# A change to a kernel

A Trainium2 kernel in Tile for eight cores. Each change is traced through the code before it is run; then its result is given, and at the end why.

## The inputs

From the reference program:

~~~python
kernel_name = 'mk_seq_postln_d1_jaxref_r8_bf8921'
_drawn_inputs = setup_float32
def setup_float32(seed: int=0):
    np.random.seed(seed)
    _w = jnp.asarray
    def _L0_attn_setup():
        import jax, jax.numpy as jnp
        import numpy as np
        DIM = 128
        HEADS = 16
        DIM_HEAD = 64
        key = jax.random.key(0)
        ks = jax.random.split(key, 6)
        inner = HEADS * DIM_HEAD
        s = lambda fan_in: 1.0 / np.sqrt(fan_in)
        return {'x': jax.random.normal(ks[0], (4, 512, DIM), dtype=jnp.float32), 'W_qkv': jax.random.normal(ks[1], (DIM, inner * 3), dtype=jnp.float32) * s(DIM), 'W_f': jax.random.normal(ks[2], (DIM_HEAD, DIM_HEAD), dtype=jnp.float32) * s(DIM_HEAD), 'b_f': jax.random.normal(ks[3], (DIM_HEAD,), dtype=jnp.float32) * 0.01, 'W_out': jax.random.normal(ks[4], (inner, DIM), dtype=jnp.float32) * s(inner), 'b_out': jax.random.normal(ks[5], (DIM,), dtype=jnp.float32) * 0.01}
    _L0_attn_in = _L0_attn_setup()
    def _L0_ffn_setup():
        import jax, jax.numpy as jnp
        import numpy as np
        NUM_EXPERTS = 8
        TOP_K = 2
        key = jax.random.key(0)
        ks = jax.random.split(key, 6)
        B, S, D, F = (2, 256, 128, 512)
        E = NUM_EXPERTS
        sd = 1.0 / np.sqrt(D)
        sf = 1.0 / np.sqrt(F)
        return {'x': jax.random.normal(ks[0], (B, S, D), dtype=jnp.float32), 'gate_w': jax.random.normal(ks[1], (E, D), dtype=jnp.float32) * sd, 'w1': jax.random.uniform(ks[2], (F, E, D), dtype=jnp.float32, minval=-sd, maxval=sd), 'b1': jax.random.uniform(ks[3], (E, F), dtype=jnp.float32, minval=-sd, maxval=sd), 'w2': jax.random.uniform(ks[4], (D, E, F), dtype=jnp.float32, minval=-sf, maxval=sf), 'b2': jax.random.uniform(ks[5], (E, D), dtype=jnp.float32, minval=-sf, maxval=sf)}
    _L0_ffn_in = _L0_ffn_setup()
    _d = {'L0_attn_x': _L0_attn_in['x'], 'L0_attn_W_qkv': _L0_attn_in['W_qkv'], 'L0_attn_W_f': _L0_attn_in['W_f'], 'L0_attn_b_f': _L0_attn_in['b_f'], 'L0_attn_W_out': _L0_attn_in['W_out'], 'L0_attn_b_out': _L0_attn_in['b_out'], 'L0_ffn_gate_w': _L0_ffn_in['gate_w'], 'L0_ffn_w1': _L0_ffn_in['w1'], 'L0_ffn_b1': _L0_ffn_in['b1'], 'L0_ffn_w2': _L0_ffn_in['w2'], 'L0_ffn_b2': _L0_ffn_in['b2']}
    _x0 = _d['L0_attn_x']
    _d['L0_attn_x'] = jax.random.normal(jax.random.fold_in(jax.random.key(0), 1), (8, 512, 128), dtype=_x0.dtype)
    del _x0
    return _d
def setup_float32(seed=0):
    import zlib
    import numpy as np
    out = dict(_drawn_inputs(seed))
    spreads = {}
    factors = {'L0_attn_b_f': 8.0, 'L0_attn_b_out': 4.464, 'L0_ffn_b1': 7.025, 'L0_ffn_b2': 4.959}
    for name, (base, spread) in spreads.items():
        noise = np.random.default_rng([zlib.crc32(name.encode()), seed]).standard_normal(out[name].shape)
        drawn = base * np.exp(spread * noise) if base else spread * noise
        out[name] = jnp.asarray(drawn.astype(out[name].dtype))
    for name, factor in factors.items():
        out[name] = (out[name] * factor).astype(out[name].dtype)
    return out
def setup_inputs():
    return {k: jnp.asarray(v).astype(jnp.bfloat16) for k, v in setup_float32(0).items()}
~~~

## The kernel

This version passes the check below.

~~~python
import concourse.bass as bass
from concourse import mybir
from concourse.masks import make_identity
from collections import deque
from contextlib import ExitStack
F32 = mybir.dt.float32
BF = mybir.dt.bfloat16
A = mybir.ActivationFunctionType
ALU = mybir.AluOpType
AX = mybir.AxisListType
def input_shard_spec():
    return {"L0_attn_x": (("core_a", "core_b", "hbm"), None, None)}
def kernel(tc, ins, outs):
    nc = tc.nc
    x = ins["L0_attn_x"]
    wqkv = ins["L0_attn_W_qkv"]
    wf = ins["L0_attn_W_f"]
    bfv = ins["L0_attn_b_f"]
    wo = ins["L0_attn_W_out"]
    bo = ins["L0_attn_b_out"]
    gw = ins["L0_ffn_gate_w"]
    w1 = ins["L0_ffn_w1"]
    b1 = ins["L0_ffn_b1"]
    w2 = ins["L0_ffn_w2"]
    b2 = ins["L0_ffn_b2"]
    out = outs[0]
    ET = mybir.EngineType
    with ExitStack() as st:
        cp = st.enter_context(tc.sbuf_pool(name="const", bufs=1))
        wk = st.enter_context(tc.sbuf_pool(name="work", bufs=3))
        sm = st.enter_context(tc.sbuf_pool(name="small", bufs=2))
        pa = st.enter_context(tc.psum_pool(name="pa", bufs=2))
        pb = st.enter_context(tc.psum_pool(name="pb", bufs=4))
        def C(shape, dt, name):
            return cp.tile(shape, dt, name=name)
        def PA():
            return pa.tile([128, 1024], F32, name="pat", tag="a")
        def PB():
            return pb.tile([128, 512], F32, name="pbt", tag="b")
        xtm = C([128, 4, 128], BF, "xtm")
        xT = C([128, 4, 128], BF, "xT")
        wqkT = C([128, 16, 128], BF, "wqkT")
        wf2 = C([128, 64], BF, "wf2")
        w1n = C([128, 4, 8, 128], BF, "w1n")
        w1s = C([128, 8, 4, 128], BF, "w1s")
        wv = C([128, 1024], BF, "wv")
        wos = C([128, 8, 128], BF, "wos")
        w2T = C([128, 32, 128], BF, "w2T")
        w1T = C([128, 4096], BF, "w1T")
        brep = C([128, 128], BF, "brep")
        nb = C([128, 64], BF, "nb")
        bcol = C([128, 1], F32, "bcol")
        b512 = C([128, 1], F32, "b512")
        borep = C([128, 128], BF, "borep")
        b2p = C([128, 128], BF, "b2p")
        bgp = C([128, 128], BF, "bgp")
        bgs = C([128, 128], BF, "bgs")
        gwT = C([128, 8], BF, "gwT")
        cst = C([128, 128], BF, "cst")
        ones = C([128, 1], BF, "ones")
        ident = C([128, 128], BF, "ident")
        warm = C([128, 8], F32, "warm")
        wrm = C([128, 128], BF, "wrm")
        sel = C([128, 2], F32, "sel")
        mh = C([128, 4], F32, "mh")
        rec = C([128, 64], BF, "rec")
        xs1 = C([128, 128], F32, "xs1")
        xs2 = C([128, 128], F32, "xs2")
        xsum = C([128, 128], BF, "xsum")
        kvT = C([128, 8, 128], BF, "kvT")
        x1m = C([128, 4, 129], BF, "x1m")
        gatep = C([128, 4, 128], BF, "gatep")
        wqf = C([128, 2048], BF, "wqf")
        kp = C([128, 4, 1024], BF, "kp")
        qp = C([128, 8, 512], BF, "qp")
        qs = C([128, 8, 512], BF, "qs")
        Kd = C([128, 8, 2], BF, "Kd")
        gt = C([128, 1024], BF, "gt")
        rn = C([128, 64], F32, "rn")
        M = C([128, 8, 128], BF, "M")
        x1T = C([128, 4, 128], BF, "x1T")
        acc = C([128, 4, 128], F32, "acc")
        accb = C([128, 4, 128], F32, "accb")
        gate = C([128, 4, 8], F32, "gate")
        of = C([128, 4, 128], BF, "of")
        every = [C([128, 8, 128], BF, f"every{h}") for h in range(3)]
        every.append(C([64, 8, 2, 128], BF, "every3"))
        ms = st.enter_context(ExitStack())
        ms.enter_context(tc.manual_schedule(engines={ET.PE, ET.Activation, ET.DVE, ET.Pool, ET.SP}))
        nc.sync.dma_start(out=wqkT[:, 8:16, :], in_=wqkv[:, 1024:2048], transpose=True)
        nc.scalar.dma_start(out=wf2[:], in_=wf[:, :].unsqueeze(0).broadcast_to([2, 64, 64]))
        nc.scalar.dma_start(out=xtm[:, 0:3], in_=x[0, 0:384].rearrange("(p t) c -> p t c", t=3))
        nc.vector.memset(warm[:], 0.0)
        nc.scalar.activation(warm[:], warm[:], A.Gelu_apprx_tanh)
        nc.vector.memset(wrm[:], 0.0)
        nc.vector.memset(cst[:], 1.0 / 128)
        nc.vector.memset(ones[:], 1.0)
        nc.vector.memset(bgp[:], 0.0)
        nc.vector.memset(bgs[:], 0.0)
        nc.vector.memset(b2p[:], 0.0)
        nc.gpsimd.dma_start(out=brep[:], in_=bfv[:].unsqueeze(0).unsqueeze(0).broadcast_to([128, 2, 64]))
        nc.gpsimd.dma_start(out=xtm[:, 3], in_=x[0, 384:512].rearrange("(q r) c -> r q c", r=2))
        make_identity(nc, ident[:])
        nc.gpsimd.dma_start(out=bgp[0:32, :], in_=b1[:, :].rearrange("e (t f) -> (e t) f", f=128))
        nc.gpsimd.dma_start(out=bgp[32:40, :], in_=gw[:, :])
        nc.gpsimd.dma_start(out=borep[:], in_=bo[:].unsqueeze(0).broadcast_to([128, 128]))
        nc.gpsimd.dma_start(out=b2p[0:8, :], in_=b2[:, :])
        nc.sync.dma_start(out=wqkT[:, 0:8, :], in_=wqkv[:, 0:1024], transpose=True)
        w1r = w1[:, :, :].rearrange("(t p) e d -> p t e d", p=128)
        for h in range(2):
            nc.sync.dma_start(out=w1n[:, :, 4 * h:4 * h + 4, :], in_=w1r[:, :, 4 * h:4 * h + 4, :])
        nc.sync.dma_start(out=wv[:], in_=wqkv[:, 2048:3072])
        nc.sync.dma_start(out=wos[:], in_=wo[:, :].rearrange("(j p) c -> p j c", p=128))
        nc.vector.memset(sel[:], 0.0)
        nc.vector.memset(sel[0:64, 0:1], 1.0)
        nc.vector.memset(sel[64:128, 1:2], 1.0)
        nc.vector.memset(mh[:], -0.5)
        nc.vector.memset(kvT[:], 0.0)
        nc.vector.memset(x1m[:], 1.0)
        nc.vector.memset(gatep[:], 0.0)
        nc.gpsimd.tensor_tensor(xs1[:], xtm[:, 0], xtm[:, 1], ALU.add)
        nc.gpsimd.tensor_tensor(xs2[:], xtm[:, 2], xtm[:, 3], ALU.add)
        nc.gpsimd.tensor_tensor(xsum[:], xs1[:], xs2[:], ALU.add)
        pw = PB()
        for i in range(24):
            nc.tensor.matmul(pw[:, 0:128], wrm[:], wrm[:], start=True, stop=True)
        wqf4 = wqf[:].rearrange("p (g j r d) -> p g r j d", g=2, r=2, d=64)
        def fold(g, dst):
            for b in range(8):
                for r in range(2):
                    rs = slice(64 * r, 64 * r + 64)
                    nc.tensor.matmul(dst[r][:, b * 64:(b + 1) * 64], wqkT[rs, g * 8 + b, :], wf2[rs, :], start=True, stop=True)
        pfk = [PB(), PB()]
        fold(1, pfk)
        pxt = pb.tile([128, 4, 128], BF, name="pxt", tag="b")
        for t in range(4):
            nc.tensor.transpose(pxt[:, t], xtm[:, t], ident[:])
        pfk4 = [p[:].rearrange("p (j d) -> p j d", j=8) for p in pfk]
        nc.scalar.activation(wqf4[:, 1, 0, 0:4], pfk4[0][:, 0:4], A.Copy)
        nc.scalar.activation(wqf4[:, 1, 0, 4:8], pfk4[0][:, 4:8], A.Copy)
        nc.vector.tensor_copy(wqf4[:, 1, 1, 0:4], pfk4[1][:, 0:4])
        nc.vector.tensor_copy(xT[:], pxt[:])
        nc.vector.tensor_copy(wqf4[:, 1, 1, 4:8], pfk4[1][:, 4:8])
        xT2 = xT[:].rearrange("p t n -> p (t n)")
        nc.vector.tensor_scalar(nb[:], brep[:, 0:64], -1.0, None, ALU.mult)
        pbc = PB()
        nc.tensor.matmul(pbc[:, 0:1], brep[:], cst[:, 0:1], start=True, stop=True)
        nc.vector.tensor_copy(bcol[:], pbc[:, 0:1])
        pfq = PA()
        fold(0, [pfq[:, 0:512], pfq[:, 512:1024]])
        pfq4 = pfq[:].rearrange("p (r j d) -> p r j d", r=2, d=64)
        for hj in range(2):
            nc.scalar.activation(wqf4[:, 0, :, 4 * hj:4 * hj + 4], pfq4[:, :, 4 * hj:4 * hj + 4], A.Copy)
        nc.vector.tensor_copy(bgs[0:32, :], bgp[0:32, :])
        nc.vector.tensor_scalar(bgs[32:40, 1:128], bgp[32:40, 0:127], bgp[32:40, 127:128], None, ALU.subtract)
        nb8 = nb[:].unsqueeze(1).broadcast_to([128, 8, 64])
        def ksum(t):
            for j in range(8):
                nc.tensor.matmul(pks[:, 4 * j + t:4 * j + t + 1], kp[:, t, j * 128:(j + 1) * 128], ones[:], start=True, stop=True)
        def GT(t, gs=(0, 1)):
            for g in gs:
                nc.tensor.matmul(pG[g][:, 0:512], xtm[:, t], kp[:, t, g * 512:(g + 1) * 512], start=False, stop=(t == 3))
        def kq_k(i):
            t, g = divmod(i, 2)
            pk = PB()
            nc.tensor.matmul(pk[:], xT[:, t], wqf[:, 1024 + g * 512:1024 + (g + 1) * 512], start=True, stop=True)
            nc.vector.tensor_tensor(
                kp[:, t, g * 512:(g + 1) * 512].rearrange("p (h d) -> p h d", h=8),
                pk[:].rearrange("p (h d) -> p h d", h=8), nb8, ALU.max)
        def kq_q(j):
            pq = PB()
            nc.tensor.matmul(pq[:], wqf[:, j * 128:(j + 1) * 128], xT2, start=True, stop=True)
            nc.scalar.activation(qp[:, j], pq[:], A.Relu, bias=bcol[:, 0:1])
        kq_k(0)
        kq_k(1)
        kq_q(0)
        pbg = pa.tile([128, 128], BF, name="pbg", tag="a")
        nc.tensor.transpose(pbg[:], bgs[:], ident[:])
        nc.vector.tensor_copy(w1s[:, :, :, 0:1].rearrange("p e t o -> p (e t o)"), pbg[:, 0:32])
        nc.vector.tensor_copy(gwT[:], pbg[:, 32:40])
        pG = [PA(), PA()]
        pks = pG[1][:, 512:544]
        kq_k(2)
        kq_q(1)
        for g in range(2):
            nc.tensor.matmul(pG[g][:, 0:512].rearrange("p (h d) -> p h d", h=8), xsum[:],
                             brep[:, 0:64].unsqueeze(1).broadcast_to([128, 8, 64]), start=True, stop=False)
        for i in range(3, 8):
            kq_k(i)
            kq_q(i - 1)
            if i == 4:
                ksum(0)
        kq_q(7)
        w2f = w2[:, :, :].rearrange("d e f -> d (e f)")
        for q in range(4):
            e0_, e1_ = 2 * q, 2 * q + 2
            nc.gpsimd.tensor_tensor(
                w1s[:, e0_:e1_, :, 1:128].rearrange("p e t d -> p t e d"),
                w1n[:, :, e0_:e1_, 0:127],
                w1n[:, :, e0_:e1_, 127:128].broadcast_to([128, 4, 2, 127]),
                ALU.subtract,
            )
            nc.sync.dma_start(
                out=w1T[:, q * 1024:(q + 1) * 1024].rearrange("p (b f) -> p b f", f=128),
                in_=w1s[:, e0_:e1_].rearrange("p e t d -> p (e t d)"),
                transpose=True,
            )
            if q < 2:
                nc.sync.dma_start(out=w2T[:, q * 16:(q + 1) * 16, :], in_=w2f[:, q * 2048:(q + 1) * 2048], transpose=True)
        ksum(1)
        ksum(2)
        ksum(3)
        nc.vector.tensor_scalar(b512[:], bcol[:], 512.0, None, ALU.mult)
        ks1 = C([128, 8], F32, "ks1")
        nc.vector.reduce_sum(ks1[:], pks.rearrange("p (j t) -> p j t", t=4), axis=AX.X)
        nc.vector.scalar_tensor_tensor(
            Kd[:], ks1[:].unsqueeze(2).broadcast_to([128, 8, 2]), b512[:, 0:1],
            sel[:].unsqueeze(1).broadcast_to([128, 8, 2]), ALU.add, ALU.mult)
        for g in range(2):
            for t in range(4):
                GT(t, (g,))
            if g == 0:
                nc.scalar.activation(gt[:, 0:512], pG[0][:, 0:512], A.Copy)
            else:
                nc.vector.tensor_copy(gt[:, 512:1024], pG[1][:, 0:512])
        pkv = {}
        def kv_mm(g):
            pkv[g] = PB()
            for j in range(4):
                jj = 4 * g + j
                nc.tensor.matmul(pkv[g][:, j * 128:(j + 1) * 128], wv[:, jj * 128:(jj + 1) * 128], gt[:, jj * 128:(jj + 1) * 128], start=True, stop=True)
        def kv_ev(g):
            p3 = pkv[g][:].rearrange("p (j d) -> p j d", j=4)
            sl = slice(4 * g, 4 * g + 4)
            nc.scalar.activation(kvT[0:64, sl, 0:64], p3[0:64, :, 0:64], A.Copy)
            nc.scalar.activation(kvT[64:128, sl, 64:128], p3[64:128, :, 64:128], A.Copy)
        kv_mm(0)
        kv_ev(0)
        pn = PB()
        pn3 = pn[:, 0:64].rearrange("p (t h) -> p t h", t=4)
        for t in range(4):
            for j in range(8):
                nc.tensor.matmul(pn3[:, t, 2 * j:2 * j + 2], qp[:, j, t * 128:(t + 1) * 128], Kd[:, j], start=True, stop=True)
        nc.vector.tensor_scalar_add(rn[:], pn[:, 0:64], 1e-6)
        with nc.allow_low_precision(reason="bf16 matmul operand"):
            nc.vector.reciprocal(rec[:, 0:16], rn[:, 0:16])
            nc.vector.reciprocal(rec[:, 16:64], rn[:, 16:64])
        Mf = M[:].rearrange("p j c -> p (j c)")
        def M_mm(g):
            p = PB()
            for j in range(4):
                jj = 4 * g + j
                nc.tensor.matmul(p[:, j * 128:(j + 1) * 128], kvT[:, jj], wos[:, jj], start=True, stop=True)
            nc.scalar.activation(Mf[:, g * 512:(g + 1) * 512], p[:], A.Copy)
        pf = [None] * 4
        def bcast(t):
            p = pb.tile([128, 8, 128], BF, name="pbcst", tag="b")
            for j in range(8):
                for r in range(2):
                    c = t * 16 + 2 * j + r
                    nc.tensor.transpose(p[64 * r:64 * r + 64, j], rec[:, c:c + 1].broadcast_to([128, 64]), ident[:])
            tok = slice(t * 128, (t + 1) * 128)
            return lambda: nc.vector.tensor_tensor(qs[:, :, tok], qp[:, :, tok], p[:], ALU.mult)
        def final(t):
            p = PA() if t < 2 else PB()
            o = p[:, 0:128]
            pf[t] = o
            nc.tensor.matmul(o, xT[:, t], ident[:], start=True, stop=False)
            nc.tensor.matmul(o, cst[:], borep[:], start=False, stop=False)
            for j in range(8):
                nc.tensor.matmul(o, qs[:, j, t * 128:(t + 1) * 128], M[:, j], start=False, stop=(j == 7))
        mvs = {}
        def bn(key, src):
            bst = sm.tile([128, 6], F32, name="bst")
            nc.vector.bn_stats(bst[:], src)
            mvs[key] = bst
        def agg(key):
            bst = mvs.pop(key)
            mv = sm.tile([128, 2], F32, name="mv")
            ve = sm.tile([128, 1], F32, name="ve")
            rstd = sm.tile([128, 1], F32, name="rstd")
            nc.vector.bn_aggr(mv[:], bst[:])
            nc.vector.tensor_scalar_add(ve[:], mv[:, 1:2], 1e-5)
            nc.gpsimd.tensor_tensor(rstd[:], ve[:], mh[:, 0:1], ALU.pow)
            mvs[key] = (mv, rstd)
        def stats(key, src):
            bn(key, src)
            agg(key)
        def apply1(t):
            mv, rstd = mvs.pop(("a", t))
            nc.vector.tensor_scalar(x1m[:, t, 1:129], pf[t], mv[:, 0:1], rstd[:, 0:1], ALU.subtract, ALU.mult)
        pts = {}
        def trP(t):
            pts[t] = pt = pb.tile([128, 128], BF, name="pt", tag="b")
            nc.tensor.transpose(pt[:], x1m[:, t, 0:128], ident[:])
        def trC(t):
            nc.vector.tensor_copy(x1T[:, t], pts.pop(t)[:])
        def tr(t):
            trP(t)
            trC(t)
        kv_mm(1)
        kv_ev(1)
        M_mm(0)
        m0 = bcast(0)
        M_mm(1)
        m0()
        m1 = bcast(1)
        final(0)
        m1()
        m2 = bcast(2)
        bn(("a", 0), pf[0])
        final(1)
        agg(("a", 0))
        m2()
        m3 = bcast(3)
        bn(("a", 1), pf[1])
        apply1(0)
        tr(0)
        agg(("a", 1))
        m3()
        rt = {}
        def logits(hf):
            rt[hf] = pl = PB()
            for tt in range(2):
                nc.tensor.matmul(pl[:, tt * 8:(tt + 1) * 8], x1T[:, 2 * hf + tt], gwT[:], start=True, stop=True)
        def router(hf):
            ts = slice(2 * hf, 2 * hf + 2)
            S = [128, 2, 8]
            mx, z, mk, th, den, dr, ex = (sm.tile(S, F32, name=n) for n in ("mx", "z", "mk", "th", "den", "dr", "ex"))
            sme = sm.tile([128, 2], F32, name="sme")
            smr = sm.tile([128, 2], F32, name="smr")
            pl3 = rt[hf][:, 0:16].rearrange("p (t e) -> p t e", t=2)
            def s0():
                for tt in range(2):
                    nc.vector.max(mx[:, tt], pl3[:, tt])
            def s1():
                nc.vector.tensor_tensor(z[:], pl3, mx[:, :, 0:1].broadcast_to(S), ALU.subtract)
                nc.vector.tensor_tensor(mk[:], pl3, mx[:, :, 1:2].broadcast_to(S), ALU.is_ge)
                nc.scalar.activation(th[:], z[:], A.Tanh, scale=0.5)
            def s2():
                nc.vector.tensor_scalar(den[:], th[:], -1.0, 1.0, ALU.mult, ALU.add)
            def s3():
                nc.vector.reciprocal(dr[:], den[:])
            def s4():
                nc.vector.scalar_tensor_tensor(ex[:], th[:], 1.0, dr[:], ALU.add, ALU.mult)
            def s5():
                nc.vector.reduce_sum(sme[:], ex[:], axis=AX.X)
            def s6():
                nc.vector.reciprocal(smr[:], sme[:])
            def s7():
                for tt in range(2):
                    nc.vector.scalar_tensor_tensor(gate[:, 2 * hf + tt], ex[:, tt], smr[:, tt:tt + 1], mk[:, tt], ALU.mult, ALU.mult)
                nc.gpsimd.tensor_copy(gatep[:, ts, 0:8], gate[:, ts])
            return [s0, s1, s2, s3, s4, s5, s6, s7]
        gTs = C([128, 4, 128], BF, "gTs")
        b2s = {}
        pgts = {}
        def b2T(hf):
            pgts[hf] = pgt = pb.tile([128, 2, 128], BF, name="pgt", tag="b")
            for tt in range(2):
                nc.tensor.transpose(pgt[:, tt], gatep[:, 2 * hf + tt], ident[:])
        def b2C(hf):
            nc.vector.tensor_copy(gTs[:, 2 * hf:2 * hf + 2], pgts.pop(hf)[:])
        def b2M(t):
            b2s[t] = PB()
            nc.tensor.matmul(b2s[t][:, 0:128], gTs[:, t], b2p[:], start=True, stop=True)
            if t % 2:
                nc.scalar.activation(accb[:, t], b2s.pop(t)[:, 0:128], A.Copy)
        outv = out[:, 0:384, :].rearrange("b (p t) c -> p b t c", t=3)
        outl = out[:, 384:512, :].rearrange("b (q r) c -> q b (r c)", r=2)
        hs_, hTs, ys = {}, {}, {}
        def H(s):
            t, ep = divmod(s, 4)
            p = PA()
            for r in range(2):
                for ft in range(4):
                    i = (2 * ep + r) * 4 + ft
                    nc.tensor.matmul(p[:, (r * 4 + ft) * 128:(r * 4 + ft + 1) * 128], w1T[:, i * 128:(i + 1) * 128], x1T[:, t], start=True, stop=True)
            hs_[s] = p
        def G(s):
            hT = wk.tile([128, 8, 128], BF, name="hT")
            nc.scalar.activation(hT[:].rearrange("p f n -> p (f n)"), hs_.pop(s)[:], A.Gelu_apprx_tanh)
            hTs[s] = hT
        def Y(s):
            t, ep = divmod(s, 4)
            hT = hTs.pop(s)
            y = PB()
            ys[s] = [y[:, 0:128], y[:, 128:256] if s < 15 else PB()[:, 0:128]]
            for r in range(2):
                for ft in range(4):
                    nc.tensor.matmul(ys[s][r], hT[:, r * 4 + ft, :], w2T[:, (2 * ep + r) * 4 + ft, :], start=(ft == 0), stop=(ft == 3))
        fill = deque()
        def filler():
            for _ in range(2 if len(fill) > 4 else 1):
                if fill:
                    fill.popleft()()
        def AC(s):
            t, ep = divmod(s, 4)
            y = ys.pop(s)
            for r in range(2):
                e = 2 * ep + r
                a_ = (acc, accb)[r][:, t]
                if e == 1 and t % 2 == 0:
                    nc.vector.tensor_scalar(a_, y[r], gate[:, t, e:e + 1], None, ALU.mult)
                else:
                    in1 = x1m[:, t, 1:129] if e == 0 else a_
                    nc.vector.scalar_tensor_tensor(a_, y[r], gate[:, t, e:e + 1], in1, ALU.mult, ALU.add)
                filler()
        def ln2_steps(t):
            key = ("b", t)
            st_ = {}
            def add():
                nc.vector.tensor_tensor(acc[:, t], acc[:, t], accb[:, t], ALU.add)
            def ag():
                bst = mvs[key]
                st_["mv"] = mv = sm.tile([128, 2], F32, name="mv")
                nc.vector.bn_aggr(mv[:], bst[:])
            def pw_():
                mv = st_["mv"]
                ve = sm.tile([128, 1], F32, name="ve")
                rstd = sm.tile([128, 1], F32, name="rstd")
                nc.vector.tensor_scalar_add(ve[:], mv[:, 1:2], 1e-5)
                nc.gpsimd.tensor_tensor(rstd[:], ve[:], mh[:, 0:1], ALU.pow)
                mvs[key] = (mv, rstd)
            def ap():
                LN2(t)
                send(t)
            skip = [lambda: None] * (2 if t < 3 else 0)
            return [add, lambda: bn(key, acc[:, t]), ag, pw_] + skip + [ap]
        def LN2(t):
            mv, rstd = mvs.pop(("b", t))
            nc.vector.tensor_scalar(of[:, t], acc[:, t], mv[:, 0:1], rstd[:, 0:1], ALU.subtract, ALU.mult)
        H(0)
        G(0)
        final(2)
        apply1(1)
        tr(1)
        H(1)
        G(1)
        logits(0)
        final(3)
        r0 = router(0)
        r0[0]()
        r0[1]()
        bn(("a", 2), pf[2])
        agg(("a", 2))
        r0[2]()
        bn(("a", 3), pf[3])
        r0[3]()
        agg(("a", 3))
        r0[4]()
        r0[5]()
        apply1(2)
        r0[6]()
        apply1(3)
        r0[7]()
        H(2)
        G(2)
        Y(0)
        AC(0)
        H(3)
        G(3)
        Y(1)
        AC(1)
        H(4)
        G(4)
        Y(2)
        AC(2)
        trP(2)
        b2T(0)
        fill.extend([lambda: trC(2), lambda: b2C(0)])
        H(5)
        G(5)
        Y(3)
        AC(3)
        cc = st.enter_context(tc.collective(replica_groups=[list(range(8))], shared_outs=[ev[:] for ev in every], sems=4))
        def send(t):
            if t == 3:
                inc = 0
                for r in range(2):
                    inc += cc.remote_dma_broadcast_einops(every[3][:, :, r], of[64 * r:64 * r + 64, 3], remote_sem=cc.sems[3], repeat="R p f -> S p R f")
                cc.wait_inc(cc.sems[3], inc, acquire=[every[3][:]])
                nc.sync.dma_start(out=outl, in_=every[3][:].rearrange("q b r c -> q b (r c)"))
                return
            inc = cc.remote_dma_broadcast_einops(every[t][:], of[:, t], remote_sem=cc.sems[t], repeat="R p f -> S p R f")
            cc.wait_inc(cc.sems[t], inc, acquire=[every[t][:]])
            nc.sync.dma_start(out=outv[:, :, t, :], in_=every[t][:])
        def b2add(t):
            nc.vector.tensor_tensor(accb[:, t], accb[:, t], b2s.pop(t)[:, 0:128], ALU.add)
        for s in range(4, 16):
            if s + 2 < 16:
                H(s + 2)
                G(s + 2)
            if s == 4:
                b2M(1)
                trP(3)
                fill.append(lambda: trC(3))
            if s == 5:
                b2M(0)
                fill.append(lambda: b2add(0))
                logits(1)
                fill.extend(router(1))
            if s == 8:
                b2T(1)
                fill.appendleft(lambda: b2C(1))
            Y(s)
            if s in (10, 11):
                b2M(s - 8)
            if s == 10:
                fill.append(lambda: b2add(2))
            if s == 15:
                fill.clear()
            AC(s)
            if s == 5:
                fill.extend(ln2_steps(0))
            if s in (7, 11):
                fill.extend(ln2_steps(s // 4))
        for f in ln2_steps(3):
            f()
~~~

## The check

Each version is built for the chip and then run in the instruction-level simulator with its race detector on. The run must end, and the outputs must be finite and agree with the reference within bounds. A version can fail by a data race, a semaphore race, a deadlock, NaN or inf, wrong values, a read of memory that it has not written, or a refusal by the build. The simulator fills memory that was never written with NaN and refuses most reads of bytes that still belong to an earlier tile. Tile gives a tile its slot at its first write; tiles of one tag take their slots in the order in which the code first writes them, while other ready work may be reordered; a deadlock over slots is found when the kernel is built. The race detector takes semaphore waits and drains, with what follows from them, as order. Queue order serves between TensorE's matmuls and transposes, except in the row-tile case below; on another engine it does not order a compute instruction's write after an earlier compute instruction's read, whatever the distance. It also counts as data races, when nothing orders them, two engines on one PSUM bank and 32-partition quadrant, reads included; two matmuls from different row tiles of one tiling mode into one bank and quadrant; and two Pool instructions in which different Q7 cores both read or both write the same 16 partitions, the cores being counted from each operand's start partition. A wait on an engine's compute instruction covers its earlier compute instructions. Most reads of SBUF or PSUM bytes last written under another tensor's name are refused, padding included.

## Change 1, to the kernel above

~~~diff
--- before.py
+++ after.py
@@ -90,6 +90,7 @@
         nc.sync.dma_start(out=wqkT[:, 8:16, :], in_=wqkv[:, 1024:2048], transpose=True)
         nc.scalar.dma_start(out=wf2[:], in_=wf[:, :].unsqueeze(0).broadcast_to([2, 64, 64]))
         nc.scalar.dma_start(out=xtm[:, 0:3], in_=x[0, 0:384].rearrange("(p t) c -> p t c", t=3))
+        nc.scalar.dma_start(out=xtm[:, 3], in_=x[0, 384:512].rearrange("(q r) c -> r q c", r=2))
         nc.vector.memset(warm[:], 0.0)
         nc.scalar.activation(warm[:], warm[:], A.Gelu_apprx_tanh)
         nc.vector.memset(wrm[:], 0.0)
@@ -99,7 +100,6 @@
         nc.vector.memset(bgs[:], 0.0)
         nc.vector.memset(b2p[:], 0.0)
         nc.gpsimd.dma_start(out=brep[:], in_=bfv[:].unsqueeze(0).unsqueeze(0).broadcast_to([128, 2, 64]))
-        nc.gpsimd.dma_start(out=xtm[:, 3], in_=x[0, 384:512].rearrange("(q r) c -> r q c", r=2))
         make_identity(nc, ident[:])
         nc.gpsimd.dma_start(out=bgp[0:32, :], in_=b1[:, :].rearrange("e (t f) -> (e t) f", f=128))
         nc.gpsimd.dma_start(out=bgp[32:40, :], in_=gw[:, :])
@@ -121,6 +121,8 @@
         nc.gpsimd.tensor_tensor(xs1[:], xtm[:, 0], xtm[:, 1], ALU.add)
         nc.gpsimd.tensor_tensor(xs2[:], xtm[:, 2], xtm[:, 3], ALU.add)
         nc.gpsimd.tensor_tensor(xsum[:], xs1[:], xs2[:], ALU.add)
+        nc.gpsimd.tensor_copy(bgs[0:32, :], bgp[0:32, :])
+        nc.gpsimd.tensor_tensor(bgs[32:40, 1:128], bgp[32:40, 0:127], bgp[32:40, 127:128].broadcast_to([8, 127]), ALU.subtract)
         pw = PB()
         for i in range(24):
             nc.tensor.matmul(pw[:, 0:128], wrm[:], wrm[:], start=True, stop=True)
@@ -132,6 +134,10 @@
                     nc.tensor.matmul(dst[r][:, b * 64:(b + 1) * 64], wqkT[rs, g * 8 + b, :], wf2[rs, :], start=True, stop=True)
         pfk = [PB(), PB()]
         fold(1, pfk)
+        pbc = PB()
+        nc.tensor.matmul(pbc[:, 0:1], brep[:], cst[:, 0:1], start=True, stop=True)
+        nc.vector.tensor_scalar(nb[:], brep[:, 0:64], -1.0, None, ALU.mult)
+        nc.vector.tensor_copy(bcol[:], pbc[:, 0:1])
         pxt = pb.tile([128, 4, 128], BF, name="pxt", tag="b")
         for t in range(4):
             nc.tensor.transpose(pxt[:, t], xtm[:, t], ident[:])
@@ -142,17 +148,11 @@
         nc.vector.tensor_copy(xT[:], pxt[:])
         nc.vector.tensor_copy(wqf4[:, 1, 1, 4:8], pfk4[1][:, 4:8])
         xT2 = xT[:].rearrange("p t n -> p (t n)")
-        nc.vector.tensor_scalar(nb[:], brep[:, 0:64], -1.0, None, ALU.mult)
-        pbc = PB()
-        nc.tensor.matmul(pbc[:, 0:1], brep[:], cst[:, 0:1], start=True, stop=True)
-        nc.vector.tensor_copy(bcol[:], pbc[:, 0:1])
         pfq = PA()
         fold(0, [pfq[:, 0:512], pfq[:, 512:1024]])
         pfq4 = pfq[:].rearrange("p (r j d) -> p r j d", r=2, d=64)
         for hj in range(2):
             nc.scalar.activation(wqf4[:, 0, :, 4 * hj:4 * hj + 4], pfq4[:, :, 4 * hj:4 * hj + 4], A.Copy)
-        nc.vector.tensor_copy(bgs[0:32, :], bgp[0:32, :])
-        nc.vector.tensor_scalar(bgs[32:40, 1:128], bgp[32:40, 0:127], bgp[32:40, 127:128], None, ALU.subtract)
         nb8 = nb[:].unsqueeze(1).broadcast_to([128, 8, 64])
         def ksum(t):
             for j in range(8):
@@ -160,6 +160,9 @@
         def GT(t, gs=(0, 1)):
             for g in gs:
                 nc.tensor.matmul(pG[g][:, 0:512], xtm[:, t], kp[:, t, g * 512:(g + 1) * 512], start=False, stop=(t == 3))
+        def corr(g):
+            nc.tensor.matmul(pG[g][:, 0:512].rearrange("p (h d) -> p h d", h=8), xsum[:],
+                             brep[:, 0:64].unsqueeze(1).broadcast_to([128, 8, 64]), start=True, stop=False)
         def kq_k(i):
             t, g = divmod(i, 2)
             pk = PB()
@@ -174,21 +177,24 @@
         kq_k(0)
         kq_k(1)
         kq_q(0)
+        kq_k(2)
+        kq_q(1)
+        kq_k(3)
+        kq_q(2)
         pbg = pa.tile([128, 128], BF, name="pbg", tag="a")
         nc.tensor.transpose(pbg[:], bgs[:], ident[:])
-        nc.vector.tensor_copy(w1s[:, :, :, 0:1].rearrange("p e t o -> p (e t o)"), pbg[:, 0:32])
-        nc.vector.tensor_copy(gwT[:], pbg[:, 32:40])
-        pG = [PA(), PA()]
-        pks = pG[1][:, 512:544]
-        kq_k(2)
-        kq_q(1)
-        for g in range(2):
-            nc.tensor.matmul(pG[g][:, 0:512].rearrange("p (h d) -> p h d", h=8), xsum[:],
-                             brep[:, 0:64].unsqueeze(1).broadcast_to([128, 8, 64]), start=True, stop=False)
-        for i in range(3, 8):
+        kq_k(4)
+        kq_q(3)
+        pG = [PA(), None]
+        for i in range(5, 8):
             kq_k(i)
             kq_q(i - 1)
-            if i == 4:
+            if i == 5:
+                corr(0)
+            if i == 6:
+                pG[1] = PA()
+                pks = pG[1][:, 512:544]
+                corr(1)
                 ksum(0)
         kq_q(7)
         w2f = w2[:, :, :].rearrange("d e f -> d (e f)")
@@ -200,6 +206,9 @@
                 w1n[:, :, e0_:e1_, 127:128].broadcast_to([128, 4, 2, 127]),
                 ALU.subtract,
             )
+            if q == 0:
+                nc.gpsimd.tensor_copy(w1s[:, :, :, 0:1].rearrange("p e t o -> p (e t o)"), pbg[:, 0:32])
+                nc.gpsimd.tensor_copy(gwT[:], pbg[:, 32:40])
             nc.sync.dma_start(
                 out=w1T[:, q * 1024:(q + 1) * 1024].rearrange("p (b f) -> p b f", f=128),
                 in_=w1s[:, e0_:e1_].rearrange("p e t d -> p (e t d)"),
~~~

### Trace

1. Hunks in order.
 - Scalar queue gains the `xtm[:, 3]` load; the Pool-queue load of the same slice goes.
 - Pool gains `tensor_copy(bgs[0:32, :], ...)` and a subtract into `bgs[32:40, 1:128]`, after `xsum`.
 - `pbc` (tag "b") with its matmul, `nb` and `bcol` move ahead of `pxt`.
 - The DVE writes of `bgs` go.
 - `corr(g)` wraps the old `xsum` by `brep` matmul.
 - The `kq` calls are regrouped; `pbg` (tag "a") is first written after `kq_q(2)`, `pG[0]` at `i == 5`, `pG[1]` at `i == 6`, with `corr(1)` and `ksum(0)` there.
 - The DVE copies from `pbg` into `w1s[..., 0:1]` and `gwT` become `nc.gpsimd.tensor_copy` inside the `q == 0` trip of the w1 loop.

2. The `xtm[:, 3]` load. The shape is unchanged: `x[0, 384:512]` as "(q r) c -> r q c" has sizes 2, 64, 128 and fills 128 partitions by 128 columns. It is a plain bf16 copy with no cast, which the Trainium skill's DMA page allows on the scalar queue. The readers are `xs2`, the transposes and `GT`; all are traced later in the code than the write, so the generated semaphores cover them.

3. Pool writing `bgs`. Who writes the bytes first? `nc.vector.memset(bgs[:], 0.0)` fills all 128 partitions, and the DMAs fill `bgp[0:32]` and `bgp[32:40]`, with the memset of `bgp` before them. The copy is [32, 128] to [32, 128]. The subtract has output [8, 127], in0 `bgp[32:40, 0:127]`, in1 `bgp[32:40, 127:128]` broadcast to [8, 127]. All operands are in SBUF, so Pool may take them. Column 0 of partitions 32 to 39 stays 0 from the memset; transposed, that is row 0 of `gwT`, as before.

4. Do the two Pool instructions conflict over cores? The copy uses partitions 0 to 31: core 0 has 0 to 15, core 1 has 16 to 31. The subtract starts at 32, so core 0 has 32 to 39. No group of 16 partitions is written by two different cores. They also read disjoint partitions of `bgp`.

5. Tag "b" with 4 slots. First writes are now `pw`, `pfk[0]`, `pfk[1]`, `pbc`, `pxt`. The fifth takes the slot of `pw`, whose only accessors are the 24 warm matmuls, earlier on PE. The next, `pk` of `kq_k(0)`, needs a freed slot, such as that of `pfk[0]`, which the two scalar Copy activations empty; neither depends on that later matmul. `kq_k(1)` and `kq_q(0)` need freed slots too: that of `pfk[1]` is emptied by the two DVE copies and that of `pbc` by `bcol`. Those DVE instructions stand before the `kq` evacuations, so no cycle forms.

6. `nb` and `bcol`. `nb` reads `brep[:, 0:64]`, written by the Pool DMA, and is written before `nb8` is used. `bcol` is written before the `Relu` bias of `kq_q(0)`. Both moves are earlier than the first reads.

7. Tag "a" with 2 slots. The order is `pfq` slot 0, `pbg` slot 1, `pG[0]` slot 0, `pG[1]` slot 1. `pG[0]` waits for the two scalar evacuations of `pfq`, already queued ahead of the Relus. `pG[1]`'s first write, `corr(1)` at `i == 6`, waits for the readers of `pbg`, and these are now on Pool, printed after `kq_q(7)`. Is that a cycle? Pool's queue before those copies holds its DMAs, `make_identity`, `xs1`, `xs2`, `xsum`, the two `bgs` writes and the `q == 0` subtract, which waits on `w1n`. `w1n` comes from sync-queue DMAs issued near the start, and none waits on PE. The copies themselves need the `pbg` transpose, which PE issues before `corr(1)`. By queue order alone, no cycle closes, although the release comes later in code order than the request. How the builder treats that inversion is not shown.

8. Accumulation. `corr(0)` at trip `i == 5` and `corr(1)` at trip `i == 6` have `start=True` on the first bank of each `pG`. `GT(0)` to `GT(3)` follow with `start=False`. `pks` is `pG[1][:, 512:544]`, the second bank, so the clears by `ksum` with `start=True` do not reach the sums in bank one. `pks` is bound at `i == 6` before `ksum(0)`; at that trip `kp[:, 0]` has been written by `kq_k(0)` and `kq_k(1)`. `ksum(1)` to `ksum(3)` come after the loop, when all of `kp` is written.

9. The last hunk's operands. `pbg = pa.tile([128, 128], BF, name="pbg", tag="a")` comes from `pa`, which is `tc.psum_pool(name="pa", bufs=2)`. So `pbg[:, 0:32]` and `pbg[:, 32:40]` are PSUM addresses. The new instructions are `nc.gpsimd.tensor_copy(..., pbg[:, 0:32])` and `nc.gpsimd.tensor_copy(gwT[:], pbg[:, 32:40])`, which bind the engine to Pool explicitly. The Trainium skill's PSUM page states that GpSimd can neither read nor write PSUM, and that an op on it with a PSUM operand fails the back end's verifier with "GPSIMD Instructions cannot access PSUM". Could the engine be reassigned? The call is `nc.gpsimd`, not an engine-agnostic one, and no line copies `pbg` to SBUF first. The suspicion stands: these two instructions are illegal.

10. The remaining data flow of that hunk. `w1s[..., 0:1]` for all eight experts is written at `q == 0`, before the first transposing DMA of `w1s`; trips 1 to 3 write only columns 1 to 127. `gwT` is written before `logits(0)`. Nothing there would fail if the reads were legal.

11. Weighing. The certain fault is the Pool read of PSUM in two instructions, met while the kernel is being built, independent of any schedule. The late release of `pbg` is at most a possible complaint of the scheduler, and queue order shows no cycle. The forecast is that the build refuses the kernel for a Pool instruction with a PSUM operand.

Verdict before the run: the build refuses it (chance of passing: 2 in 100).

### Result

The version was refused by the build.

~~~text
ValueError: I-338 (InstTensorCopy): ins[0], tensor 'pbg_296', is in PSUM, which the Pool engine (nc.gpsimd) cannot read or write, and the compiler refuses it. Issue this instruction on nc.vector or nc.scalar, or give it a tensor in SBUF
~~~

## Trying a fix

Step 9 found it: I-338's ins[0], `pbg_296`, is `pbg`, and the `gwT` copy repeats the slip. Moving both to DVE where printed would deadlock `corr(1)` through `kq_k(7)`, so they follow the transpose. Step 4 also missed `xsum`: the Pool subtract's core 0 meets its core 2.

~~~diff
--- before.py
+++ after.py
@@ -123,5 +123,5 @@
         nc.gpsimd.tensor_tensor(xsum[:], xs1[:], xs2[:], ALU.add)
         nc.gpsimd.tensor_copy(bgs[0:32, :], bgp[0:32, :])
-        nc.gpsimd.tensor_tensor(bgs[32:40, 1:128], bgp[32:40, 0:127], bgp[32:40, 127:128].broadcast_to([8, 127]), ALU.subtract)
+        nc.vector.tensor_scalar(bgs[32:40, 1:128], bgp[32:40, 0:127], bgp[32:40, 127:128], None, ALU.subtract)
         pw = PB()
         for i in range(24):
@@ -184,4 +184,6 @@
         pbg = pa.tile([128, 128], BF, name="pbg", tag="a")
         nc.tensor.transpose(pbg[:], bgs[:], ident[:])
+        nc.vector.tensor_copy(w1s[:, :, :, 0:1].rearrange("p e t o -> p (e t o)"), pbg[:, 0:32])
+        nc.vector.tensor_copy(gwT[:], pbg[:, 32:40])
         kq_k(4)
         kq_q(3)
@@ -207,7 +209,4 @@
                 ALU.subtract,
             )
-            if q == 0:
-                nc.gpsimd.tensor_copy(w1s[:, :, :, 0:1].rearrange("p e t o -> p (e t o)"), pbg[:, 0:32])
-                nc.gpsimd.tensor_copy(gwT[:], pbg[:, 32:40])
             nc.sync.dma_start(
                 out=w1T[:, q * 1024:(q + 1) * 1024].rearrange("p (b f) -> p b f", f=128),
~~~

DVE may read PSUM, and both copies now precede `corr(1)` and the DVE work behind it, so `pbg` is released without a cycle. The subtract on DVE needs only memsets and DMAs; the Pool copy left starts at partition 0, so its cores match those of `xsum`. No tile or slot count grows. The remaining risk is a fault in the regrouped `kq` calls that the refusal hid; the traced slots show none. Chance of passing: 88 in 100.

The patched version passed the check.

The pass confirms that, with both reads of `pbg` on DVE before `corr(1)`, the build and the check accept the kernel, which was not run on a chip. The patch cures the fault. Besides the two illegal copies, it takes one more instruction back from Pool, the subtract into `bgs[32:40, 1:128]`. By the check's rule for Pool that subtract needs order after `xsum`, since its core 0 and core 2 of `xsum` write the same 16 partitions. The rule does not ask for shared bytes. The refusal came first, and the patch took out both the two illegal copies and the Pool subtract.

## Why change 1 failed

The deciding rule is that the Pool engine can neither read nor write PSUM; the PSUM page of the Trainium skill states it too. In the kernel before the change the same two copies stood on `nc.vector`, and that engine protected them. The Pool writes of `bgs` did not cause the refusal: their operands lie in SBUF.

On a chip. The build refuses this version, so no program exists and nothing reaches a chip.

The trace in hindsight. Step 9 decided it: it followed `pbg` to the PSUM pool, saw the explicit `nc.gpsimd`, and cited the rule that the message repeats.

Step 7's doubt, the Pool readers of `pbg` printed after `corr(1)` asks for its slot, is not settled: the build stopped on the PSUM operand, and no result of a slot check of that order is shown. The patched version does not have it, because its copies of `pbg` precede `corr(1)` in code order. Its pass does settle, for this check, the doubts closed in steps 2, 5, 6 and 8, whose lines it keeps. Of steps 3 and 4 it settles only the Pool copy into `bgs[0:32, :]`, since the subtract went back to DVE. Step 4 compared only the copy and the subtract: it left out `xsum`, whose core 2 works on partitions 32 to 47, where the subtract uses core 0.

To carry over. When a change moves an instruction to `nc.gpsimd`, trace every operand back to the pool that made it; a tile from a PSUM pool makes the build refuse the instruction.
